# Setup and attention prologue reordered: gate-row matmuls spread over the peeled transpose groups, second query projection moved before the first row maxima

A Trainium2 kernel in raw Bass, reviewed for correctness before it was run.

## The reference

~~~python
import numpy as np
import jax
import jax.numpy as jnp
def _softmax(x, axis=-1):
    return jax.nn.softmax(x, axis=axis)
def _gelu(x):
    return jax.nn.gelu(x, approximate=True)
def _silu(x):
    return jax.nn.silu(x)
def _sigmoid(x):
    return jax.nn.sigmoid(x)
def _layernorm(x, axis=-1, eps=1e-05):
    m = jnp.mean(x, axis=axis, keepdims=True)
    v = jnp.var(x, axis=axis, keepdims=True)
    return (x - m) / jnp.sqrt(v + eps)
def _scatter_add(tgt, idx, src, axis=0):
    return tgt.at[idx].add(src)
def _segment_sum(src, seg, n):
    return jax.ops.segment_sum(src, seg, n)
kernel_name = 'mk_adaln_d1_jaxref_r8_15ef0c'
def setup_inputs(seed: int=0):
    np.random.seed(seed)
    _w = jnp.asarray
    def _L0_attn_setup():
        import jax, jax.numpy as jnp
        import numpy as np
        B, L, E = (4, 256, 128)
        H, DK = (16, 64)
        key = jax.random.key(seed)
        k1, k2, k3, k4, k5 = jax.random.split(key, 5)
        s_in = 1.0 / np.sqrt(E)
        s_fc = 1.0 / np.sqrt(H * DK)
        return {'X': jax.random.normal(k1, (B, L, E), dtype=jnp.float32), 'W_qkv': jax.random.uniform(k2, (E, 3 * H * DK), minval=-s_in, maxval=s_in, dtype=jnp.float32), 'b_qkv': jax.random.uniform(k3, (3 * H * DK,), minval=-s_in, maxval=s_in, dtype=jnp.float32), 'W_fc': jax.random.uniform(k4, (H * DK, E), minval=-s_fc, maxval=s_fc, dtype=jnp.float32), 'b_fc': jax.random.uniform(k5, (E,), minval=-s_fc, maxval=s_fc, dtype=jnp.float32)}
    _L0_attn_in = _L0_attn_setup()
    def _L0_ffn_setup():
        import jax, jax.numpy as jnp
        import numpy as np
        EPS_LN = 1e-05
        EPS_GATE = 1e-08
        def layer_norm(x, gamma, beta):
            mu = jnp.mean(x, axis=-1, keepdims=True)
            var = jnp.mean(jnp.square(x - mu), axis=-1, keepdims=True)
            return (x - mu) * jax.lax.rsqrt(var + EPS_LN) * gamma + beta
        key = jax.random.key(seed)
        ks = jax.random.split(key, 8)
        B, S, D, E, H = (4, 512, 128, 4, 256)
        s_in = 1.0 / np.sqrt(D)
        s_h = 1.0 / np.sqrt(H)
        return {'h': jax.random.normal(ks[0], (B, S, D), dtype=jnp.float32), 'router_w': jax.random.uniform(ks[1], (E, D), jnp.float32, -s_in, s_in), 'rn_g': jnp.ones((D,), jnp.float32), 'rn_b': jnp.zeros((D,), jnp.float32), 'w1': jax.random.uniform(ks[2], (E, D, H), jnp.float32, -s_in, s_in), 'ln_g': jnp.ones((E, H), jnp.float32), 'ln_b': jnp.zeros((E, H), jnp.float32), 'w2': jax.random.uniform(ks[3], (E, H, D), jnp.float32, -s_h, s_h), 'on_g': jnp.ones((D,), jnp.float32), 'on_b': jnp.zeros((D,), jnp.float32)}
    _L0_ffn_in = _L0_ffn_setup()
    _L0_c = _w((lambda *s: np.random.randn(*s).astype(np.float32) * 0.05)(4, 128))
    _L0_wmod = _w((lambda *s: np.random.randn(*s).astype(np.float32) * 0.05)(128, 6 * 128) * 128 ** (-0.5))
    _d = {'L0_attn_X': _L0_attn_in['X'], 'L0_attn_W_qkv': _L0_attn_in['W_qkv'], 'L0_attn_b_qkv': _L0_attn_in['b_qkv'], 'L0_attn_W_fc': _L0_attn_in['W_fc'], 'L0_attn_b_fc': _L0_attn_in['b_fc'], 'L0_ffn_router_w': _L0_ffn_in['router_w'], 'L0_ffn_rn_g': _L0_ffn_in['rn_g'], 'L0_ffn_rn_b': _L0_ffn_in['rn_b'], 'L0_ffn_w1': _L0_ffn_in['w1'], 'L0_ffn_ln_g': _L0_ffn_in['ln_g'], 'L0_ffn_ln_b': _L0_ffn_in['ln_b'], 'L0_ffn_w2': _L0_ffn_in['w2'], 'L0_ffn_on_g': _L0_ffn_in['on_g'], 'L0_ffn_on_b': _L0_ffn_in['on_b'], 'L0_c': _L0_c, 'L0_wmod': _L0_wmod}
    _x0 = _d['L0_attn_X']
    _d['L0_attn_X'] = jax.random.normal(jax.random.fold_in(jax.random.key(seed), 1), (4, 1024, 128), dtype=_x0.dtype)
    del _x0
    return _d
def reference(L0_attn_X, L0_attn_W_qkv, L0_attn_b_qkv, L0_attn_W_fc, L0_attn_b_fc, L0_ffn_router_w, L0_ffn_rn_g, L0_ffn_rn_b, L0_ffn_w1, L0_ffn_ln_g, L0_ffn_ln_b, L0_ffn_w2, L0_ffn_on_g, L0_ffn_on_b, L0_c, L0_wmod):
    def _L0_attn_ref(X, W_qkv, b_qkv, W_fc, b_fc):
        import jax, jax.numpy as jnp
        import numpy as np
        B, L, E = (4, 256, 128)
        H, DK = (16, 64)
        b, l, _ = X.shape
        qkv = X @ W_qkv + b_qkv
        qkv = qkv.reshape(b, l, H, 3 * DK).transpose(0, 2, 1, 3)
        Q, K, V = jnp.split(qkv, 3, axis=-1)
        scores = jnp.einsum('bhqd,bhkd->bhqk', Q, K) / np.sqrt(DK).astype(np.float32)
        attn = jax.nn.softmax(scores, axis=-1)
        out = jnp.einsum('bhqk,bhkv->bhqv', attn, V)
        out = out.transpose(0, 2, 1, 3).reshape(b, l, H * DK)
        return out @ W_fc + b_fc
    def _L0_ffn_ref(h, router_w, rn_g, rn_b, w1, ln_g, ln_b, w2, on_g, on_b):
        import jax, jax.numpy as jnp
        import numpy as np
        EPS_LN = 1e-05
        EPS_GATE = 1e-08
        def layer_norm(x, gamma, beta):
            mu = jnp.mean(x, axis=-1, keepdims=True)
            var = jnp.mean(jnp.square(x - mu), axis=-1, keepdims=True)
            return (x - mu) * jax.lax.rsqrt(var + EPS_LN) * gamma + beta
        D = h.shape[-1]
        h_norm = layer_norm(h, rn_g, rn_b)
        g = jax.nn.softmax(jnp.einsum('bsd,ed->bse', h_norm, router_w), axis=-1)
        top2_w, top2_idx = jax.lax.top_k(g, 2)
        top2_w = top2_w / (jnp.sum(top2_w, axis=-1, keepdims=True) + EPS_GATE)
        hid = jnp.einsum('bsd,edh->bseh', h, w1)
        hid = jax.nn.relu(layer_norm(hid, ln_g, ln_b))
        expert_out = jnp.einsum('bseh,ehd->bsed', hid, w2)
        idx = jnp.broadcast_to(top2_idx[..., None], top2_idx.shape + (D,))
        top2_out = jnp.take_along_axis(expert_out, idx, axis=-2)
        out = jnp.sum(top2_out * top2_w[..., None], axis=-2)
        return layer_norm(out, on_g, on_b)
    x = L0_attn_X
    mod = (_silu(L0_c) @ L0_wmod).reshape(L0_c.shape[0], 6, 1, -1)
    sa, ca, ga, sb, cb, gb = (mod[:, 0], mod[:, 1], mod[:, 2], mod[:, 3], mod[:, 4], mod[:, 5])
    ga = (2 * (ga >= 0) - 1) * jnp.maximum(jnp.abs(ga), 0.25)
    gb = (2 * (gb >= 0) - 1) * jnp.maximum(jnp.abs(gb), 0.25)
    h = _layernorm(x, axis=-1) * (1 + ca) + sa
    x = x + ga * _L0_attn_ref(h, L0_attn_W_qkv, L0_attn_b_qkv, L0_attn_W_fc, L0_attn_b_fc)
    h = _layernorm(x, axis=-1) * (1 + cb) + sb
    x = x + gb * _L0_ffn_ref(h, L0_ffn_router_w, L0_ffn_rn_g, L0_ffn_rn_b, L0_ffn_w1, L0_ffn_ln_g, L0_ffn_ln_b, L0_ffn_w2, L0_ffn_on_g, L0_ffn_on_b)
    return x
_drawn_inputs = setup_inputs
def setup_inputs(seed=0):
    import zlib
    import numpy as np
    out = dict(_drawn_inputs(seed))
    spreads = {'L0_ffn_rn_g': (1.0, 0.542),
     'L0_ffn_rn_b': (0.0, 0.306),
     'L0_ffn_ln_g': (1.0, 0.6),
     'L0_ffn_ln_b': (0.0, 1.017),
     'L0_ffn_on_g': (1.0, 0.6),
     'L0_ffn_on_b': (0.0, 0.963)}
    factors = {'L0_attn_W_qkv': 8.0,
     'L0_attn_b_qkv': 3.848,
     'L0_attn_W_fc': 4.353,
     'L0_attn_b_fc': 29.484}
    for name, (base, spread) in spreads.items():
        noise = np.random.default_rng([zlib.crc32(name.encode()), seed]).standard_normal(out[name].shape)
        drawn = base * np.exp(spread * noise) if base else spread * noise
        out[name] = jnp.asarray(drawn.astype(out[name].dtype))
    for name, factor in factors.items():
        out[name] = (out[name] * factor).astype(out[name].dtype)
    return out
~~~

## The kernel before

This version passed the check below.

Parts that the change does not touch are left out, as marked.

~~~python
from contextlib import ExitStack
import concourse.bass as bass
from concourse import mybir
F32 = mybir.dt.float32
F32R = mybir.dt.float32r
ACT = mybir.ActivationFunctionType
ALU = mybir.AluOpType
AX = mybir.AxisListType.X
P = 128
EPS = 1e-5
EPS_GATE = 1e-8
GUARD = 0.25
ds = bass.ds
def flat(ap):
    return ap.rearrange("p a b -> p (a b)")
def wait(eng, sem, value):
    if not isinstance(value, int) or value > 0:
        eng.wait_ge(sem, value)
def run_pairs(eng, count, body, first=None, last=None):
    if first:
        first()
    body(0, 0)
# ... lines 23 to 36 left out
def build(nc, X, W_qkv, b_qkv, W_fc, b_fc, router_w, rn_g, rn_b, w1, ln_g, ln_b, w2, on_g, on_b, c, wmod, out):
    B, L, E = X.shape
    HD = W_fc.shape[0]
    DK = 64
    H = HD // DK
    assert E == P and L == 1024 and H == 16 and B == 4
    with ExitStack() as ctx:
# ... lines 44 to 48 left out
        def sb(name, shape, dt=F32):
            return ctx.enter_context(nc.sbuf_tensor(name, shape, dt))
# ... lines 51 to 63 left out
        g.x_in = ctx.enter_context(nc.semaphore("x_in"))
        with ExitStack() as two:
            g.hT_hi = two.enter_context(nc.sbuf_tensor("hT_hi", [P, B * L], F32R))
            g.hT_lo = two.enter_context(nc.sbuf_tensor("hT_lo", [P, B * L], F32R))
# ... lines 68 to 70 left out
C_LNG, C_LNB, C_RNG, C_RNB, C_BFC, C_RW, C_C, C_BQ, C_BK, C_BV = 0, 8, 16, 17, 18, 19, 23, 27, 35, 43
N_VEC = 51
def setup_stage(nc, g):
    b_qkv, b_fc, router_w, rn_g, rn_b, ln_g, ln_b, on_g, on_b, c, wmod = g.small
    B, L = g.B, g.L
    GROUPS = B * L // 512
    with ExitStack() as ctx:
        def sb(name, shape, dt=F32):
            return ctx.enter_context(nc.sbuf_tensor(name, shape, dt))
        def sem(name):
            return ctx.enter_context(nc.semaphore(name))
# ... lines 82 to 88 left out
        TILES = 4 * GROUPS
# ... lines 90 to 95 left out
        ps_a = ctx.enter_context(nc.psum_tensor("ps_a", [P, 512], F32))
        ps_m = ctx.enter_context(nc.psum_tensor("ps_m", [P, B, 512], F32))
        ps_x = ctx.enter_context(nc.psum_tensor("ps_x", [P, 2, 512], F32))
        ps_b = ctx.enter_context(nc.psum_tensor("ps_b", [P, 512], F32))
# ... lines 100 to 103 left out
        s_v = sem("s_v")
        s_mod, s_modrep, s_onrep, s_bv, s_silu, s_modT = (sem("s_mod"), sem("s_modrep"), sem("s_onrep"), sem("s_bv"),
                                                          sem("s_silu"), sem("s_modT"))
        s_st, s_mv, s_sd, s_rs, s_xn, s_xt = sem("s_st"), sem("s_mv"), sem("s_sd"), sem("s_rs"), sem("s_xn"), sem("s_xt")
        s_h, s_hi, s_lo = sem("s_h"), sem("s_hi"), sem("s_lo")
        xv = g.X.rearrange("b l e -> (b l) e").rearrange("(t p) e -> p t e", p=P)
        N_ROW_DMAS = 15
        block = ctx.enter_context(nc.Block())
        @block.sync
        def _(sp):
            for b in range(B):
                sp.dma_start(x[:, 8 * b:8 * b + 8, :], xv[:, 8 * b:8 * b + 8, :]).then_inc(s_x[b], 16)
            sp.dma_start(wm[:, :], wmod).then_inc(s_wm, 16)
            sp.dma_start(wfc[:, :, :], g.W_fc.rearrange("(k p) e -> p k e", p=P)).then_inc(s_wfc, 16)
        @block.gpsimd
        def _(pool):
            nc.gpsimd.memset(g.ident[:, :], 0.0).then_inc(s_id, 1)
            nc.gpsimd.memset(g.ones[:, :], 1.0).then_inc(s_const, 1)
            nc.gpsimd.memset(g.eps[:, :], EPS).then_inc(s_const, 1)
            pool.wait_ge(s_id, 1)
# ... lines 124 to 132 left out
        def _(act):
            A = nc.scalar
            act.dma_start(rows[C_LNG:C_LNG + 8, :], ln_g.rearrange("e (a h) -> (e a) h", h=P)).then_inc(s_rows, 16)
            act.dma_start(rows[C_LNB:C_LNB + 8, :], ln_b.rearrange("e (a h) -> (e a) h", h=P)).then_inc(s_rows, 16)
            act.dma_start(rows[C_RNG:C_RNG + 1, :], rn_g.rearrange("(a h) -> a h", a=1)).then_inc(s_rows, 16)
            act.dma_start(rows[C_RNB:C_RNB + 1, :], rn_b.rearrange("(a h) -> a h", a=1)).then_inc(s_rows, 16)
            act.dma_start(rows[C_BFC:C_BFC + 1, :], b_fc.rearrange("(a h) -> a h", a=1)).then_inc(s_rows, 16)
            act.dma_start(rows[C_RW:C_RW + 4, :], router_w).then_inc(s_rows, 16)
            act.dma_start(rows[C_C:C_C + 4, :], c).then_inc(s_rows, 16)
            bv = b_qkv.rearrange("(p h t d) -> t p h d", h=2, t=3, d=64)
            for col, t in ((C_BQ, 0), (C_BK, 1), (C_BV, 2)):
                for hh in range(2):
                    act.dma_start(rows[col:col + 8, 64 * hh:64 * hh + 64], bv[t, :, hh, :]).then_inc(s_rows, 16)
            act.dma_start(on_row[0:1, 0:P], on_g.rearrange("(a h) -> a h", a=1)).then_inc(s_rows, 16)
            act.dma_start(on_row[0:1, P:2 * P], on_b.rearrange("(a h) -> a h", a=1)).then_inc(s_rows, 16)
            act.wait_ge(s_vecT, 1)
            A.activation(silu[:, 0, :], g.vecT[:, C_C:C_C + 4], ACT.Exp, scale=-1.0).then_inc(s_exp, 1)
            A.activation(flat(g.on_rep[:, :, :]), ps_a[:, 256:512], ACT.Copy).then_inc(s_onrep, 1)
            act.wait_ge(s_modrep, 1)
            act.wait_ge(s_const, 2)
            A.activation(g.mod_rep[:, 1, :, :], ps_m[:, :, 0:P], ACT.Copy)
            A.activation(g.mod_rep[:, 0, :, :], ps_m[:, :, P:2 * P], ACT.Identity, bias=g.ones[:, 0:1])
            A.activation(g.mod_rep[:, 2, :, :], ps_m[:, :, 2 * P:3 * P], ACT.Copy)
            act.wait_ge(s_mv, 1)
            A.activation(sd[:, :], mv[:, :, 1], ACT.Sqrt, bias=g.eps[:, 0:1]).then_inc(s_sd, 1)
            act.wait_ge(s_modT, 1)
            for n in range(GROUPS):
                cols, b = slice(n * 512, n * 512 + 512), n * 512 // L
                act.wait_ge(s_xt, n + 1)
                A.activation(g.hT[:, cols], ps_x[:, n % 2, :], ACT.Identity, scale=g.modT[:, 1, b:b + 1],
                             bias=g.modT[:, 0, b:b + 1]).then_inc(s_h, 1)
                act.wait_ge(s_h, n + 1)
                A.activation(g.hT_hi[:, cols], g.hT[:, cols], ACT.Copy).then_inc(s_hi, 1)
        @block.vector
        def _(dve):
            done = [0]
            def link(ins):
                done[0] += 1
                ins.then_inc(s_v, 1)
                dve.wait_ge(s_v, done[0])
            V = nc.vector
            def token_stats(b):
                dve.wait_ge(s_x[b], 16)
                for t in range(8 * b, 8 * b + 8):
                    last = V.bn_stats(st[:, t, :], x[:, t, :])
                last.then_inc(s_st, 1)
            token_stats(0)
            token_stats(1)
            dve.wait_ge(s_vec, 1)
            V.tensor_copy(g.vecT[:, 0:N_VEC], ps_a[:, 0:N_VEC]).then_inc(s_vecT, 1)
            token_stats(2)
            dve.wait_ge(s_vecT, 1)
# ... lines 185 to 187 left out
            link(V.tensor_tensor(silu[:, 3, :], silu[:, 2, :], g.vecT[:, C_C:C_C + 4], ALU.mult))
            V.tensor_copy(silu_rep[:, :, :], silu[:, 3, :].unsqueeze(2).to_broadcast([P, B, P])).then_inc(s_silu, 1)
            token_stats(3)
            dve.wait_ge(s_st, B)
# ... lines 192 to 212 left out
            link(V.tensor_scalar(tmpT[:, 2, :], ga, 0.0, 2.0, ALU.is_ge, ALU.mult))
            link(V.scalar_tensor_tensor(g.gaT[:, :], tmpT[:, 2, :], 1.0, tmpT[:, 1, :], op0=ALU.subtract, op1=ALU.mult))
            dve.wait_ge(s_bv, 1)
            link(V.tensor_tensor(tmpT[:, 3, 0:1], ps_b[:, 64:65], g.vecT[:, C_BFC:C_BFC + 1], ALU.add))
            V.tensor_scalar(g.gacT[:, :], g.gaT[:, :], tmpT[:, 3, 0:1], None, ALU.mult)
        @block.tensor
        def _(pe):
            T = nc.tensor
            pe.wait_ge(s_id, 2)
            pe.wait_ge(s_const, 2)
            pe.wait_ge(s_rows, 16 * N_ROW_DMAS)
            T.matmul(ps_a[:, 256:512], g.ones[0:1, :], on_row[0:1, :], start=True, stop=True)
            T.transpose(ps_a[:, 0:N_VEC], rows[0:N_VEC, :], g.ident[0:N_VEC, 0:N_VEC]).then_inc(s_vec, 1)
            pe.wait_ge(s_wm, 16)
            pe.wait_ge(s_silu, 1)
            for k in range(6):
                last = T.matmul(ps_b[:, 4 * k:4 * k + 4], wm[:, k * P:(k + 1) * P], silu[:, 3, :], start=True, stop=True)
            last.then_inc(s_mod, 1)
            for b in range(B):
                last = T.matmul(ps_m[:, b, 0:3 * P], silu_rep[:, b, :], wm[:, 3 * P:6 * P], start=True, stop=True)
            last.then_inc(s_modrep, 1)
            def body(n, u):
                pe.wait_ge(s_xn, n + 1)
                wait(pe, s_h, n - 1)
                for i in range(4):
                    last = T.transpose(ps_x[:, u, i * P:(i + 1) * P], xn[:, u, i, :], g.ident[:, :])
                last.then_inc(s_xt, 1)
            run_pairs(pe, GROUPS, body)
            pe.wait_ge(s_wfc, 16)
            pe.wait_ge(s_modT, 1)
            for k in range(8):
                last = T.matmul(ps_b[:, 64:65], wfc[:, k, :], g.vecT[:, C_BV + k:C_BV + k + 1],
                                start=(k == 0), stop=(k == 7))
            last.then_inc(s_bv, 1)
def attention_stage(nc, g):
    B, L, H = g.B, g.L, g.H
    NP = B * H // 2
    PAIRS = H // 2
    SCALE = 0.125
    with ExitStack() as ctx:
        def sb(name, shape, dt=F32):
            return ctx.enter_context(nc.sbuf_tensor(name, shape, dt))
        def psum(name, shape):
            return ctx.enter_context(nc.psum_tensor(name, shape, F32))
        def sem(name):
            return ctx.enter_context(nc.semaphore(name))
        QA = sb("QA", [P, 2, 2, L], F32R)
        QB = sb("QB", [P, 2, 2, L], F32R)
        KA = sb("KA", [P, 2, 2, L], F32R)
        KB = sb("KB", [P, 2, 2, L], F32R)
        V = sb("V", [P, 2, 8, P])
        PR = sb("PR", [P, 8, 2, 512])
        ACC = sb("ACC", [P, 2, 2, 512])
        Wraw = sb("Wraw", [P, 2, 2, 3, 64])
        Whi = sb("Whi", [P, 2, 2, 64], F32R)
        Wlo = sb("Wlo", [P, 2, 2, 64], F32R)
        bias = sb("bias", [P, 2, 2])
        Wfc = sb("Wfc", [P, 2, P])
        hcur = sb("hcur", [P, L])
        raw = sb("raw", [P, 2, 512])
        SUM = sb("SUM", [P, 512])
        O = sb("O", [P, 512])
        NMH = sb("NMH", [P, 2, 2, 4, 2])
        NM = sb("NM", [P, 2, 2, 4])
# ... lines 277 to 279 left out
        ps_o = psum("ps_o", [P, 2, 512])
        ps_w2 = psum("ps_w2", [P, 2, 512])
        s_init = sem("a_init")
        s_gb = sem("a_gate_rows")
# ... lines 284 to 302 left out
                i = s - 6
                return 1, 0, i // 4, i % 4
            i = s - 14
            return 1, 1, i // 4, i % 4
        UNITS = {0: ("k", 1, 0), 1: ("k", 1, 1), 2: ("sums", -1, 1), 3: ("q", 1, 0),
                 6: ("rows", 0, 1), 7: ("v", 1, 0), 8: ("q", 1, 1), 9: ("fc", -1, 1),
                 10: ("sums", 0, 0), 11: ("v", 1, 1), 14: ("rows", 1, 0), 15: ("fc", 0, 0)}
        INVERT = {2: (-1, 1, (0,)), 4: (-1, 1, (1,)), 5: (-1, 1, (2,)), 7: (-1, 1, (3,)),
                  10: (0, 0, (0,)), 11: (0, 0, (1,)), 12: (0, 0, (2,)), 13: (0, 0, (3,))}
        LAST_ON_POOL = 6
        ORDER = sorted(UNITS)
        def unit_at(n, s):
            if s not in UNITS:
                return None
            kind, d, ch = UNITS[s]
            if isinstance(n, int) and not 0 <= n + d < NP:
                return None
            return kind, n + d, ch
        FIRST_UNITS = [("k", 0), ("k", 1), ("q", 0), ("v", 0), ("v", 1), ("rows", 0), ("q", 1)]
        def unit_u(s, u):
            return u if UNITS[s][1] == 0 else 1 - u
        def raw_count(kind, m, ch):
            return 4 * m + (2 if kind == "q" else 0) + ch + 1
        def has(n):
            return not isinstance(n, int) or 0 <= n < NP
        def batch_cols(m, ch):
            b = m // PAIRS
            return ds(b * L + ch * 512, 512) if not isinstance(b, int) else slice(b * L + ch * 512, b * L + ch * 512 + 512)
        def col(base, m):
            p = m % PAIRS
            return ds(p + base, 1) if not isinstance(p, int) else slice(base + p, base + p + 1)
        def half(h):
            return slice(64 * h, 64 * h + 64)
        def other(h):
            return slice(64 - 64 * h, 128 - 64 * h)
        def run(eng, pair, first, last=None):
            run_pairs(eng, NP, pair, first, last)
        block = ctx.enter_context(nc.Block())
        @block.sync
        def _(sp):
            def load_w(m, u):
                wait(sp, v_proj, 2 * m - 2)
                p = m % PAIRS
                src = wqkv[:, p:p + 1, :, :, :] if isinstance(p, int) else wqkv[:, ds(p, 1), :, :, :]
                sp.dma_start(Wraw[:, u, :, :, :], src).then_inc(wraw_in[u], 16)
            def load_h(m):
                wait(sp, v_proj, 2 * m)
                b = m // PAIRS
                src = g.hT[:, b * L:(b + 1) * L] if isinstance(b, int) else g.hT[:, ds(b * L, L)]
                sp.dma_start(hcur[:, :], src).then_inc(hcur_in, 16)
            def load_fc(m, u):
                wait(sp, fc_mm, 2 * m - 2)
                p = m % PAIRS
                src = wfc_v[:, p:p + 1, :] if isinstance(p, int) else wfc_v[:, ds(p, 1), :]
                sp.dma_start(Wfc[:, u:u + 1, :], src).then_inc(wfc_in[u], 16)
            def dup_k(m, u, ch):
# ... lines 359 to 394 left out
        def _(pool):
            G = nc.gpsimd
# ... lines 397 to 424 left out
        def _(act):
            A = nc.scalar
            def split_w(m, u):
# ... lines 428 to 433 left out
                last.then_inc(w_hi, 1)
            def unit(kind, m, u, ch, ps_w):
                q = slice(ch * 512, ch * 512 + 512)
                if kind in "qk":
# ... lines 438 to 441 left out
                    else:
                        act.wait_ge(k_lo, 2 * m + ch + 1)
                    A.activation(raw[:, ch, :], ps_w, ACT.Identity, bias=bias[:, u, ty:ty + 1]).then_inc(raw_in, 1)
                    act.wait_ge(raw_in, raw_count(kind, m, ch))
                    for h in range(2):
                        last = A.activation(X[half(h), u, h, q], raw[half(h), ch, :], ACT.Copy)
                    last.then_inc(hi, 1)
                elif kind == "v":
                    act.wait_ge(v_proj, 2 * m + ch + 1)
                    A.activation(flat(V[:, u, 4 * ch:4 * ch + 4, :]), ps_w, ACT.Copy).then_inc(v_copied, 1)
                elif kind == "sums":
                    act.wait_ge(sums_mm, 2 * m + ch + 1)
                    wait(act, o_norm, 2 * m + ch)
                    A.activation(SUM[:, :], ps_w, ACT.Copy).then_inc(sums_in, 1)
            def first():
                split_w(0, 0)
# ... lines 458 to 461 left out
            def copy_o(n, ch):
                act.wait_ge(pv_done, 16 * n + 8 * ch + 8)
                wait(act, fc_mm, 2 * n + ch)
                A.activation(O[:, :], ps_o[:, ch, :], ACT.Copy).then_inc(o_copied, 1)
            def pair(n, u):
                for s in range(16):
# ... lines 468 to 475 left out
                    if x and x[0] not in ("rows", "fc"):
                        unit(x[0], x[1], unit_u(s, u), x[2], ps_w2[:, ORDER.index(s) % 2, :])
                    if s == 10:
                        copy_o(n, 0)
# ... lines 480 to 483 left out
            def last():
                copy_o(NP - 1, 1)
                unit("sums", NP - 1, 1, 1, ps_w2[:, 0, :])
            run(act, pair, first, last)
        @block.vector
        def _(dve):
            D = nc.vector
# ... lines 491 to 495 left out
            def reduce_max(m, ch, h, i, count, banks=ps_mx):
                if h == 0 and i == 0:
                    wait(dve, mx_both, 2 * m + ch - 1)
                for kc in range(2):
                    dve.wait_ge(mx_done, 2 * count - 1 + kc)
                    D.tensor_reduce(NMH[:, ch, h, i, kc:kc + 1], banks[:, kc, :], AX, ALU.max, negate=True).then_inc(mx_red, 1)
                if h == 1 and i == 3:
                    dve.wait_ge(mx_red, 2 * count)
                    wait(dve, rows_t, 2 * m + ch - 1)
                    D.tensor_tensor(NM[:, ch, :, :], NMH[:, ch, :, :, 0], NMH[:, ch, :, :, 1], ALU.min).then_inc(mx_both, 1)
            def unit(kind, m, u, ch, ps_w):
                q = slice(ch * 512, ch * 512 + 512)
                if kind == "k":
# ... lines 509 to 512 left out
                elif kind == "q":
# ... lines 514 to 516 left out
                    last.then_inc(q_lo, 1)
                elif kind == "rows":
                    dve.wait_ge(rows_t, 2 * m + ch + 1)
                    for h in range(2):
                        top = slice(64 - 64 * h, 68 - 64 * h)
                        rows = ps_w[top, h * P:(h + 1) * P].unsqueeze(1).to_broadcast([4, 4, P])
                        last = D.tensor_tensor(QB[top, u, h, q].rearrange("p (i q) -> p i q", i=4), rows, mask[top, :, :], ALU.mult)
                    last.then_inc(neg_rows, 1)
                elif kind == "fc":
                    dve.wait_ge(fc_mm, 2 * m + ch + 1)
                    wait(dve, fc_added, 2 * m + ch)
                    cols = batch_cols(m, ch)
                    D.tensor_tensor(g.attnT[:, cols], g.attnT[:, cols], ps_w, ALU.add).then_inc(fc_added, 1)
            def invert(m, ch, part):
                q = slice(part * P, part * P + P)
                dve.wait_ge(sums_in, 2 * m + ch + 1)
                D.reciprocal(SUM[:, q], SUM[:, q]).then_inc(recip, 1)
                if part == 3:
                    dve.wait_ge(recip, 4 * (2 * m + ch + 1))
                    dve.wait_ge(o_copied, 2 * m + ch + 1)
                    D.tensor_tensor(O[:, :], O[:, :], SUM[:, :], ALU.mult).then_inc(o_norm, 1)
            def first():
                split_w(0, 0)
                for kind, ch in FIRST_UNITS[:3]:
                    unit(kind, 0, 0, ch, None)
                for i in range(8):
                    reduce_max(0, 0, i // 4, i % 4, i + 1, (ps_mx, ps_s)[i % 2])
                dve.wait_ge(s_mask, 3)
                dve.wait_ge(s_init, 4)
                unit("rows", 0, 0, 0, ps_w2[:, 1, :])
                unit("q", 0, 0, 1, None)
                for i in range(2):
                    reduce_max(0, 1, i // 4, i % 4, i + 9)
                split_w(1, 1)
            def pair(n, u):
                for s in range(16):
                    d, ch, h, i = place(s)
                    if has(n + d):
                        reduce_max(n + d, ch, h, i, 16 * n + s + 11)
                    x = unit_at(n, s)
                    if x:
                        unit(x[0], x[1], unit_u(s, u), x[2], ps_w2[:, ORDER.index(s) % 2, :])
                    if s in INVERT and has(n + INVERT[s][0]):
                        for part in INVERT[s][2]:
                            invert(n + INVERT[s][0], INVERT[s][1], part)
                    if s == 10 and has(n + 2):
                        split_w(n + 2, u)
                    if isinstance(n, int) and n == 1 and s in range(3, 9):
                        gate_rows(s - 3)
            def gate_rows(step):
                gb, t = g.mod_rep[:, 2, :, :], g.mod_rep[:, 3, :, :]
                if step:
                    dve.wait_ge(s_gb, step)
# ... lines 570 to 577 left out
                elif step == 4:
                    ins = D.tensor_tensor(gb, t, g.on_rep[:, 0:1, :].to_broadcast([P, B, P]), ALU.mult)
                else:
                    ins = D.tensor_tensor(t, t, g.on_rep[:, 1:2, :].to_broadcast([P, B, P]), ALU.mult)
                ins.then_inc(s_gb, 1)
            def last():
# ... lines 584 to 587 left out
                for part in range(4):
                    invert(NP - 1, 1, part)
                unit("fc", NP - 1, 1, 1, ps_w2[:, 1, :])
            run(dve, pair, first, last)
        @block.tensor
        def _(pe):
            T = nc.tensor
            def unit(kind, m, u, ch, ps_w):
                q = slice(ch * 512, ch * 512 + 512)
                if kind in "qk":
                    ty = 0 if kind == "q" else 1
                    pe.wait_ge(w_lo, m + 1)
                    hi, lo = g.hT_hi[:, batch_cols(m, ch)], g.hT_lo[:, batch_cols(m, ch)]
                    wh, wl = flat(Whi[:, ty, :, :]), flat(Wlo[:, ty, :, :])
                    T.matmul(ps_w[:, :], wh, hi, start=True, stop=False)
                    T.matmul(ps_w[:, :], wl, hi, start=False, stop=False)
                    T.matmul(ps_w[:, :], wh, lo, start=False, stop=True).then_inc(q_proj if kind == "q" else k_proj, 1)
                elif kind == "v":
                    pe.wait_ge(hcur_in, 16 * (m + 1))
# ... lines 607 to 612 left out
                elif kind == "rows":
                    for h in range(2):
                        last = T.matmul(ps_w[64 - 64 * h:68 - 64 * h, h * P:(h + 1) * P], NM[:, ch, h, :], g.ident[:, :],
                                        start=True, stop=True)
                    last.then_inc(rows_t, 1)
                elif kind == "sums":
                    pe.wait_ge(added, 14 * m + 7 * ch + 7)
                    for h in range(2):
                        last = T.matmul(ps_w[half(h), :], g.ones[:, 0:64], ACC[:, ch, h, :], start=True, stop=True)
                    last.then_inc(sums_mm, 1)
                elif kind == "fc":
                    pe.wait_ge(o_norm, 2 * m + ch + 1)
                    pe.wait_ge(wfc_in[u], 16 * (m // 2 + 1))
                    T.matmul(ps_w[:, :], Wfc[:, u, :], O[:, :], start=True, stop=True).then_inc(fc_mm, 1)
            def freed(kind, m, ch):
                if kind == "k" or kind == "q":
                    pe.wait_ge(raw_in, raw_count(kind, m, ch))
                else:
                    pe.wait_ge({"v": v_copied, "rows": neg_rows, "sums": sums_in, "fc": fc_added}[kind], 2 * m + ch + 1)
            def max_half(m, u, ch, h, i, kc, count, banks=ps_mx, ahead=0):
                if h == 0 and i == 0 and kc == 0:
# ... lines 634 to 639 left out
                T.matmul(banks[:, kc, :], QA[:, u, h, q:q + P], KA[:, u, h, kc * 512:(kc + 1) * 512],
                         start=True, stop=True).then_inc(mx_done, 1)
            def scores(n, u, s):
                ch, t = divmod(s, 8)
# ... lines 644 to 649 left out
                for h in range(2):
                    wait(pe, exp_done, 32 * n + 2 * s + h - 1)
                    T.matmul(ps_s[:, h, :], KA[:, u, h, k], QA[:, u, h, q], start=True, stop=False)
                    T.matmul(ps_s[:, h, :], KB[:, u, h, k], QB[:, u, h, q], start=False, stop=True).then_inc(scored, 1)
            def times_v(n, u, s):
                ch, t = divmod(s, 8)
                pe.wait_ge(exp_done, 32 * n + 2 * s + 2)
                if t == 0:
                    wait(pe, o_copied, 2 * n + ch - 1)
                    pe.wait_ge(v_copied, 2 * n + 2)
                for h in range(2):
                    last = T.matmul(ps_o[half(h), ch, :], V[:, u, t, half(h)], PR[:, t, h, :], start=(t == 0), stop=(t == 7))
                last.then_inc(pv_done, 1)
            def first():
                for k, (kind, ch) in enumerate(FIRST_UNITS):
                    if k >= 2:
                        freed(FIRST_UNITS[k - 2][0], 0, FIRST_UNITS[k - 2][1])
                    if kind == "rows":
                        for i in range(8):
                            for kc in range(2):
                                max_half(0, 0, 0, i // 4, i % 4, kc, i, (ps_mx, ps_s)[i % 2], 1)
                        pe.wait_ge(mx_both, 1)
                    unit(kind, 0, 0, ch, ps_w2[:, k % 2, :])
                for i in range(2):
                    for kc in range(2):
                        max_half(0, 0, 1, i // 4, i % 4, kc, i + 8)
                freed("rows", 0, 0)
                freed("q", 0, 1)
            def v_of_last_step(n, u, s):
                if s > 0:
                    times_v(n, u, s - 1)
                elif has(n - 1):
                    times_v(n - 1, 1 - u, 15)
            def pair(n, u):
                for s in range(16):
                    d, ch, h, i = place(s)
                    grp = (n + d, u if d == 0 else 1 - u, ch, h, i)
                    scores(n, u, s)
                    if has(n + d):
                        max_half(*grp, 0, 16 * n + s + 10)
                    x = unit_at(n, s)
                    if not x or x[0] == "rows":
                        v_of_last_step(n, u, s)
                    if x:
                        k = ORDER.index(s) - 2
                        before = unit_at(n, ORDER[k]) if k >= 0 else has(n - 1) and unit_at(n - 1, ORDER[k])
                        if before:
                            freed(*before)
                        if x[0] == "rows":
                            pe.wait_ge(mx_both, 2 * x[1] + x[2] + 1)
                        unit(x[0], x[1], unit_u(s, u), x[2], ps_w2[:, ORDER.index(s) % 2, :])
                    if x and x[0] != "rows":
                        v_of_last_step(n, u, s)
                    if has(n + d):
                        max_half(*grp, 1, 16 * n + s + 10)
            def last():
                times_v(NP - 1, 1, 15)
                freed("sums", NP - 1, 0)
                unit("sums", NP - 1, 1, 1, ps_w2[:, 0, :])
                freed("fc", NP - 1, 0)
                unit("fc", NP - 1, 1, 1, ps_w2[:, 1, :])
            run(pe, pair, first, last)
def router_stage(nc, g, f):
    B, L = g.B, g.L
    GROUPS = B * L // 512
    TILES = 4 * GROUPS
    GPB = L // 512
    with ExitStack() as ctx:
        def sb(name, shape, dt=F32):
            return ctx.enter_context(nc.sbuf_tensor(name, shape, dt))
        def sem(name):
            return ctx.enter_context(nc.semaphore(name))
# ... lines 722 to 736 left out
        ps_y = ctx.enter_context(nc.psum_tensor("ps_y", [P, 2, 512], F32))
        ps_n = ctx.enter_context(nc.psum_tensor("ps_n", [P, 2, 512], F32))
        ps_c = ctx.enter_context(nc.psum_tensor("ps_c", [P, 2, 512], F32))
        ps_l = ctx.enter_context(nc.psum_tensor("ps_l", [P, 512], F32))
        ps_v = ctx.enter_context(nc.psum_tensor("ps_v", [P, 512], F32))
# ... lines 742 to 755 left out
        def _(pool):
            G = nc.gpsimd
# ... lines 758 to 776 left out
        def _(act):
            A = nc.scalar
            act.wait_ge(f.s_w, 32)
            A.activation(f.w1_hi[:, :, :], f.w1[:, :, :], ACT.Copy).then_inc(s_w1hi, 1)
            act.wait_ge(s_mv, 1)
            A.activation(sd[:, :], mv[:, :, 1], ACT.Sqrt, bias=g.eps[:, 0:1]).then_inc(s_sd, 1)
            def centred(n):
                act.wait_ge(s_cm, n + 1)
                if n >= 2:
                    act.wait_ge(s_logit, n - 1)
                A.activation(hc[:, n % 2, :], ps_c[:, n % 2, :], ACT.Copy).then_inc(s_hc, 1)
                A.activation(sq[:, n % 2, :], ps_c[:, n % 2, :], ACT.Square).then_inc(s_sq, 1)
            for n in range(GROUPS):
# ... lines 790 to 793 left out
                A.activation(hT[:, n % 2, :], ps_n[:, n % 2, :], ACT.Identity, scale=g.modT[:, 4, n // GPB:n // GPB + 1],
                             bias=g.modT[:, 3, n // GPB:n // GPB + 1]).then_inc(s_hT, 1)
                act.wait_ge(s_hT, n + 1)
                A.activation(f.hT2_hi[:, 512 * n:512 * n + 512], hT[:, n % 2, :], ACT.Copy).then_inc(s_hi, 1)
                if n >= 1:
                    centred(n - 1)
            centred(GROUPS - 1)
            act.wait_ge(s_logit, GROUPS)
            A.activation(sd2[:, :], ps_v[:, 0:TILES], ACT.Sqrt, bias=g.eps[:, 0:1]).then_inc(s_sd2, 1)
            act.wait_ge(s_ex, 1)
            A.activation(f.lg[:, 3, :, :], f.lg[:, 2, :, :], ACT.Exp).then_inc(s_e, 1)
        @block.vector
        def _(dve):
            D = nc.vector
# ... lines 808 to 815 left out
            D.tensor_scalar(g.rw[:, 0:4], g.vecT[:, C_RW:C_RW + 4], g.vecT[:, C_RNG:C_RNG + 1], None, ALU.mult)
            D.tensor_scalar(g.rw[:, 4:8], g.vecT[:, C_RW:C_RW + 4], g.vecT[:, C_RNB:C_RNB + 1], None, ALU.mult).then_inc(s_rw, 1)
            dve.wait_ge(s_sum, 1)
            link(D.tensor_copy(g.rw_sum[:, :], ps_v[:, 64:68]))
# ... lines 820 to 872 left out
        def _(pe):
            T = nc.tensor
# ... lines 875 to 880 left out
            pe.wait_ge(s_rw, 1)
            T.matmul(ps_v[:, 64:68], g.ones[:, :], g.rw[:, 4:8], start=True, stop=True).then_inc(s_sum, 1)
            run_pairs(pe, GROUPS, body)
            pe.wait_ge(s_cen, 3)
            def centring(n, u):
                pe.wait_ge(s_hT, n + 1)
                wait(pe, s_sq, n - 1)
                T.matmul(ps_c[:, u, :], centre[:, :], hT[:, u, :], start=True, stop=True).then_inc(s_cm, 1)
            def logits(n, u):
                pe.wait_ge(s_hc, n + 1)
# ... lines 891 to 910 left out
def experts_stage(nc, g, f):
    B, L = g.B, g.L
    GROUPS = B * L // 512
    GPB = L // 512
    TILES = 4 * GROUPS
    lg, lt, cmp_ = f.lg, f.lt, f.cmp
    with ExitStack() as ctx:
        def sb(name, shape, dt=F32):
            return ctx.enter_context(nc.sbuf_tensor(name, shape, dt))
        def sem(name):
            return ctx.enter_context(nc.semaphore(name))
# ... lines 922 to 942 left out
        ps_h = ctx.enter_context(nc.psum_tensor("ps_h", [P, 2, 4, 256], F32))
        ps_t = ctx.enter_context(nc.psum_tensor("ps_t", [P, 2, 512], F32))
        ps_e = ctx.enter_context(nc.psum_tensor("ps_e", [P, 2, 4, P], F32))
# ... lines 946 to 988 left out
        def _(pool):
            G = nc.gpsimd
# ... lines 991 to 995 left out
            def finish(m, u):
# ... lines 997 to 1001 left out
                pool.wait_ge(n4_done, m + 1)
                G.tensor_tensor(t4[:, :, :], n4[:, :, :], g.mod_rep[:, 2, at(b, 1), :].to_broadcast([P, 4, P]), ALU.mult).then_inc(t4_done, 1)
                pool.wait_ge(t4_done, m + 1)
                G.tensor_tensor(t5[:, :, :], t4[:, :, :], g.mod_rep[:, 3, at(b, 1), :].to_broadcast([P, 4, P]), ALU.add).then_inc(t5_done, 1)
                pool.wait_ge(t5_done, m + 1)
                wait(pool, stored, 16 * m)
# ... lines 1008 to 1010 left out
        def _(act):
            A = nc.scalar
# ... lines 1013 to 1025 left out
            def body(n, u):
                for i in range(4):
# ... lines 1028 to 1035 left out
                    if has(n):
                        k = 4 * n + i
                        act.wait_ge(aggr, k + 1)
                        wait(act, inv, k - 1)
                        A.activation(sd3[:, i % 2, :], mv3[:, i % 2, :, 1], ACT.Sqrt, bias=g.eps[:, 0:1]).then_inc(root, 1)
            def root_of_output(m):
                act.wait_ge(aggr4, m + 1)
                wait(act, inv4, m)
                A.activation(sd4[:, :], mv4[:, :, 1], ACT.Sqrt, bias=g.eps[:, 0:1]).then_inc(root4, 1)
            run(act, body)
            root_of_output(GROUPS - 1)
        @block.vector
        def _(dve):
            D = nc.vector
# ... lines 1050 to 1085 left out
            def gated_sum(m, u, i, experts):
                for e in experts:
                    gate = f.gate[:, at(4 * m + i, 1), e]
                    if e == 0:
                        dve.wait_ge(outs, 4 * m + i + 1)
                        if i == 0:
                            wait(dve, c4_done, m - 1)
                        D.tensor_scalar(o[:, u, i, :], ps_e[:, i % 2, e, :], gate, None, ALU.mult).then_inc(gated, 1)
                    else:
                        dve.wait_ge(gated, 16 * m + 4 * i + e)
# ... lines 1096 to 1110 left out
            def finish_last(m):
# ... lines 1112 to 1116 left out
                dve.wait_ge(last_done, 1)
                D.tensor_tensor(last_o, last_o, g.mod_rep[:, 2, b:b + 1, :].to_broadcast([P, 4, P]), ALU.mult).then_inc(last_done, 1)
                dve.wait_ge(last_done, 2)
                D.tensor_tensor(last_o, last_o, g.mod_rep[:, 3, b:b + 1, :].to_broadcast([P, 4, P]), ALU.add).then_inc(last_done, 1)
                dve.wait_ge(last_done, 3)
                D.tensor_tensor(last_o, last_o, f.x2[:, 4 * m:4 * m + 4, :], ALU.add).then_inc(last_done, 1)
# ... lines 1123 to 1172 left out
        def _(pe):
            T = nc.tensor
# ... lines 1175 to 1214 left out
def ffn_stage(nc, g):
    B, L = g.B, g.L
    TILES = B * L // P
    with ExitStack() as ctx:
        f = Shared()
        def sb(name, shape, dt=F32):
            return ctx.enter_context(nc.sbuf_tensor(name, shape, dt))
# ... lines 1222 to 1233 left out
        f.s_w = ctx.enter_context(nc.semaphore("w_in"))
        router_stage(nc, g, f)
        experts_stage(nc, g, f)
_INS = ['L0_attn_X', 'L0_attn_W_qkv', 'L0_attn_b_qkv', 'L0_attn_W_fc', 'L0_attn_b_fc', 'L0_ffn_router_w', 'L0_ffn_rn_g',
        'L0_ffn_rn_b', 'L0_ffn_w1', 'L0_ffn_ln_g', 'L0_ffn_ln_b', 'L0_ffn_w2', 'L0_ffn_on_g', 'L0_ffn_on_b', 'L0_c', 'L0_wmod']
def kernel(**inputs):
# ... lines 1240 to 1244 left out
    for name in _INS:
        a = np.ascontiguousarray(inputs[name])
        arrays[f"in_{name}"] = a
        args.append(nc.dram_tensor(f"in_{name}", a.shape, mybir.dt.from_np(a.dtype), kind="ExternalInput").ap())
    args.append(nc.dram_tensor("out_0", inputs['L0_attn_X'].shape, F32, kind="ExternalOutput").ap())
# ... lines 1250 to 1253 left out
~~~

## The change

The change shortens the critical path at the start of the kernel. In setup, the four matmuls that replicate the modulation rows leave the front of the TensorE stream and are issued one each after transpose groups 0, 1, 6 and 7, and ScalarE evacuates them after its hT loop. In the attention prologue, the second query chunk is projected before the first row maxima and the rows unit. TensorE and ScalarE then have work while the first query and key chunks are being prepared. The PSUM bank of the rows unit and the VectorE order follow the new list.

~~~diff
--- before.py
+++ after.py
@@ -147,13 +147,9 @@
             act.dma_start(on_row[0:1, P:2 * P], on_b.rearrange("(a h) -> a h", a=1)).then_inc(s_rows, 16)
             act.wait_ge(s_vecT, 1)
             A.activation(silu[:, 0, :], g.vecT[:, C_C:C_C + 4], ACT.Exp, scale=-1.0).then_inc(s_exp, 1)
             A.activation(flat(g.on_rep[:, :, :]), ps_a[:, 256:512], ACT.Copy).then_inc(s_onrep, 1)
-            act.wait_ge(s_modrep, 1)
             act.wait_ge(s_const, 2)
-            A.activation(g.mod_rep[:, 1, :, :], ps_m[:, :, 0:P], ACT.Copy)
-            A.activation(g.mod_rep[:, 0, :, :], ps_m[:, :, P:2 * P], ACT.Identity, bias=g.ones[:, 0:1])
-            A.activation(g.mod_rep[:, 2, :, :], ps_m[:, :, 2 * P:3 * P], ACT.Copy)
             act.wait_ge(s_mv, 1)
             A.activation(sd[:, :], mv[:, :, 1], ACT.Sqrt, bias=g.eps[:, 0:1]).then_inc(s_sd, 1)
             act.wait_ge(s_modT, 1)
             for n in range(GROUPS):
@@ -162,8 +158,12 @@
                 A.activation(g.hT[:, cols], ps_x[:, n % 2, :], ACT.Identity, scale=g.modT[:, 1, b:b + 1],
                              bias=g.modT[:, 0, b:b + 1]).then_inc(s_h, 1)
                 act.wait_ge(s_h, n + 1)
                 A.activation(g.hT_hi[:, cols], g.hT[:, cols], ACT.Copy).then_inc(s_hi, 1)
+            act.wait_ge(s_modrep, B)
+            A.activation(g.mod_rep[:, 1, :, :], ps_m[:, :, 0:P], ACT.Copy)
+            A.activation(g.mod_rep[:, 0, :, :], ps_m[:, :, P:2 * P], ACT.Identity, bias=g.ones[:, 0:1])
+            A.activation(g.mod_rep[:, 2, :, :], ps_m[:, :, 2 * P:3 * P], ACT.Copy)
         @block.vector
         def _(dve):
             done = [0]
             def link(ins):
@@ -227,17 +227,17 @@
             pe.wait_ge(s_silu, 1)
             for k in range(6):
                 last = T.matmul(ps_b[:, 4 * k:4 * k + 4], wm[:, k * P:(k + 1) * P], silu[:, 3, :], start=True, stop=True)
             last.then_inc(s_mod, 1)
-            for b in range(B):
-                last = T.matmul(ps_m[:, b, 0:3 * P], silu_rep[:, b, :], wm[:, 3 * P:6 * P], start=True, stop=True)
-            last.then_inc(s_modrep, 1)
             def body(n, u):
                 pe.wait_ge(s_xn, n + 1)
                 wait(pe, s_h, n - 1)
                 for i in range(4):
                     last = T.transpose(ps_x[:, u, i * P:(i + 1) * P], xn[:, u, i, :], g.ident[:, :])
                 last.then_inc(s_xt, 1)
+                if isinstance(n, int):
+                    b = n if n < 2 else n - GROUPS + B
+                    T.matmul(ps_m[:, b, 0:3 * P], silu_rep[:, b, :], wm[:, 3 * P:6 * P], start=True, stop=True).then_inc(s_modrep, 1)
             run_pairs(pe, GROUPS, body)
             pe.wait_ge(s_wfc, 16)
             pe.wait_ge(s_modT, 1)
             for k in range(8):
@@ -317,9 +317,9 @@
             kind, d, ch = UNITS[s]
             if isinstance(n, int) and not 0 <= n + d < NP:
                 return None
             return kind, n + d, ch
-        FIRST_UNITS = [("k", 0), ("k", 1), ("q", 0), ("v", 0), ("v", 1), ("rows", 0), ("q", 1)]
+        FIRST_UNITS = [("k", 0), ("k", 1), ("q", 0), ("v", 0), ("v", 1), ("q", 1), ("rows", 0)]
         def unit_u(s, u):
             return u if UNITS[s][1] == 0 else 1 - u
         def raw_count(kind, m, ch):
             return 4 * m + (2 if kind == "q" else 0) + ch + 1
@@ -536,16 +536,16 @@
                     dve.wait_ge(o_copied, 2 * m + ch + 1)
                     D.tensor_tensor(O[:, :], O[:, :], SUM[:, :], ALU.mult).then_inc(o_norm, 1)
             def first():
                 split_w(0, 0)
-                for kind, ch in FIRST_UNITS[:3]:
-                    unit(kind, 0, 0, ch, None)
+                for kind, ch in FIRST_UNITS:
+                    if kind in "kq":
+                        unit(kind, 0, 0, ch, None)
                 for i in range(8):
                     reduce_max(0, 0, i // 4, i % 4, i + 1, (ps_mx, ps_s)[i % 2])
                 dve.wait_ge(s_mask, 3)
                 dve.wait_ge(s_init, 4)
-                unit("rows", 0, 0, 0, ps_w2[:, 1, :])
-                unit("q", 0, 0, 1, None)
+                unit("rows", 0, 0, 0, ps_w2[:, 0, :])
                 for i in range(2):
                     reduce_max(0, 1, i // 4, i % 4, i + 9)
                 split_w(1, 1)
             def pair(n, u):
@@ -672,10 +672,10 @@
                     unit(kind, 0, 0, ch, ps_w2[:, k % 2, :])
                 for i in range(2):
                     for kc in range(2):
                         max_half(0, 0, 1, i // 4, i % 4, kc, i + 8)
+                freed("q", 0, 1)
                 freed("rows", 0, 0)
-                freed("q", 0, 1)
             def v_of_last_step(n, u, s):
                 if s > 0:
                     times_v(n, u, s - 1)
                 elif has(n - 1):
~~~

## The check

The check is the build for the chip, then a run in the instruction-level simulator with its race detector on. The run must end, and the outputs must be finite and agree with the reference within bounds. The ways it can end:

A. it passes
B. a data race: two accesses to the same memory (SBUF, PSUM or DRAM) that nothing orders, a PSUM bank conflict among them
C. a semaphore race: a wait that different increments can meet, or an increment or clear that is not ordered with a wait and can change what the wait sees
D. deadlock or hang: instructions wait on each other for ever, whether the build finds the cycle, the simulator stops, or the run times out
E. NaN or inf turns up in an output or on the way
F. wrong values: finite, but they differ from the reference by more than the check allows
G. a read of memory that was never written or still holds another tile's data, or an access out of bounds
H. the build refuses the kernel: no space, an operand or instruction that the hardware rules do not allow, or a check of the builder such as low-precision accumulation
I. the chip stops the program with an error

## The review, before the run

**Setup, trip count.** `b = n if n < 2 else n - GROUPS + B` with GROUPS = 8 and B = 4 is right only if `run_pairs` passes Python ints for n = 0, 1, 6 and 7.
- Most of its body is hidden, but other callers fix its shape. `gate_rows` needs an int n == 1. `has(n + 2)` is always true for a register n, so the last two trips must be peeled.
- The ints then give b = 0, 1, 2, 3, each once.
- `s_modrep` rises by 1 four times, all from TensorE in order, and ScalarE waits for B = 4. No subset of increments can meet that wait.

**Setup, memory.**
- Each matmul has its own bank of `ps_m`, with `start=True`. ps_a, ps_m, ps_x and ps_b occupy 1+4+2+1 = 8 banks, so no bank is shared with the transposes.
- ScalarE reads ps_m only after all four matmuls.
- `silu_rep` and `wm` are ready through `s_silu` and `s_wm`, both waited before the loop. No visible line rewrites them.
- `act.wait_ge(s_const, 2)` remains, so `g.ones` and `g.eps` stay ordered.
- The mod_rep writes now end the ScalarE stream with no increment. VectorE's `g.gacT` write already ended its stream that way in the passing version, so the block end orders such writes. The visible mod_rep readers are in later blocks.

**Setup, deadlock.** TensorE's transposes need `s_xn` and `s_h`. Neither depends on mod_rep, and ScalarE no longer waits on `s_modrep` before producing `s_sd` or `s_h`. There is no cycle.

**Prologue, banks.** With `k % 2`, the seven units use banks k0:0, k1:1, q0:0, v0:1, v1:0, q1:1, rows:0.
- q1 waits `v_copied >= 1`. rows waits `v_copied >= 2`.
- VectorE's rows unit now reads `ps_w2[:, 0, :]`, which matches.
- ScalarE's loop is hidden. Its four lines fit an enumeration of FIRST_UNITS with `k % 2`, which would give q1 bank 1.
- Pair 0 reuses bank 0 at s=0 and bank 1 at s=1. Both are covered by `freed("q", 0, 1)` (raw_in >= 4) and `freed("rows", 0, 0)` (neg_rows >= 1).

**Prologue, progress.**
- VectorE now finishes q1 before any reduction. q1 needs ScalarE's copy, which needs TensorE's q1. That unit is issued before the maxima and waits only on v0. No cycle.
- `raw[:, 1, :]` is guarded by `k_lo >= 2`, which VectorE's k1 unit supplies earlier.
- The k/q order stays k0, k1, q0, q1, so `raw_count` values 1 to 4 and the `hi` order hold.

**Prologue, overlap.**
- ScalarE writes QA columns 512:1024 while the first maxima read columns 0:512. These are disjoint, and steady state does the same (q1 at s=8, maxima from s=6).
- VectorE's write for q1 now precedes `s_init`. The q0 write already did, on the same partitions, so the pool initialisation must be disjoint from it.
- ps_s is safe before scores because rows still waits `mx_both >= 1`.

**Least trusted place.** The hidden copies that complete Q and K across partition halves (`dup_k` and any query counterpart) and the hidden wait in `max_half` deserve the least trust. Formerly q1 was projected only after TensorE had passed the first maxima's wait. A q1 copy can now be in flight while that wait is pending.

If both query chunks increment one DMA semaphore and the wait asks only for q0's share, q1's increments could meet it. The Trainium skill's page "DMA: Bandwidth & Descriptors" describes this hazard and advises one semaphore per in-flight slot. The author does this visibly with `wraw_in[u]`, `wfc_in[u]` and `s_x[b]`. Per-chunk semaphores, a wait for the total, or a query path through engine counters would make it safe. The visible code does not settle which it is.

**Numerics and build.** Arithmetic, shapes and operand kinds are unchanged.

Chances: A 0.62, B 0.07, C 0.18, D 0.04, E 0.01, F 0.04, G 0.01, H 0.02, I 0.01.

Forecast: A

## The result

The version passed the check.

## Which parts matter

Each of these was run through the same check:

- the change without its part at lines 151 to 155 (from `act.wait_ge(s_modrep, 1)`) of the kernel before: deadlocked ("DeadlockException: Deadlock detected! / simulate(): machine quiescent with 32 timeline(s) still parked — deadlock: /   core 0 I-134: parked on SemWait { wait: SyncWait { sync_type: semaphore, id: 115, ant_name: Some("s_modrep"), wait_mode: sem_ge_imm, wait_value: Some(1), wait_reg: None }, receive_overhead_ns: 4 }")
- the change without its part at lines 166 to 166 (from `@block.vector`) of the kernel before: read memory that it had not written, or went out of bounds ("RuntimeError: Attempt to read data for sbuf tensor mod_rep (id: 14) accessed memory that's uninitialized")
- the change without its part at lines 231 to 240 (from `for b in range(B):`) of the kernel before: deadlocked ("DeadlockException: Deadlock detected! / simulate(): machine quiescent with 8 timeline(s) still parked — deadlock: /   core 0 I-170: parked on SemWait { wait: SyncWait { sync_type: semaphore, id: 115, ant_name: Some("s_modrep"), wait_mode: sem_ge_imm, wait_value: Some(4), wait_reg: None }, receive_overhead_ns: 8 }")

## Why

**Setup, position of the evacuation.** The first matmul into `ps_m` now follows the group 0 transposes, which wait on `pe.wait_ge(s_xn, n + 1)`. ScalarE therefore must not wait on `s_modrep` before its Sqrt increments `s_sd`.
- The run without the part at lines 151 to 155 shows this. In code order ScalarE has `act.wait_ge(s_modrep, 1)` first and the Sqrt later. TensorE has the `s_xn` wait first and the first `s_modrep` increment later.
- The run deadlocked, parked on `s_modrep` with wait_value 1. ScalarE waits for TensorE's increment. TensorE waits for `s_xn`, whose producer is left out. That `s_xn` needs `s_sd` is inferred from the names and fits the deadlock.

**Setup, the count.** Each matmul carries `.then_inc(s_modrep, 1)`, and ScalarE waits for `act.wait_ge(s_modrep, B)`, which is 4.
- The run without the part at lines 231 to 240 keeps the old loop, which increments once. It deadlocked on wait_value Some(4), because the old single increment cannot meet the new wait.
- The formula gives b = 0, 1, 2, 3 for int n = 0, 1, 6, 7. The peeling inside `run_pairs` is left out. The pass shows that at least four increments arrive.
- Had the late wait stayed at 1, `s_xt` would not have covered the rest. Its eighth increment is on the group 7 transposes, which come before that trip's matmul into bank 3. Bank 3 would then be read with nothing ordering it (not run).

**Setup, the data.** Of the three copies, the one into `g.mod_rep[:, 2, :, :]` still has to happen. The run without the part at line 166 failed with "sbuf tensor mod_rep (id: 14) accessed memory that's uninitialized". Their source banks are separate: `ps_a`, `ps_m`, `ps_x` and `ps_b` fill 1 + 4 + 2 + 1 = 8 banks, so the interleaved matmuls never share a bank with the transposes. `act.wait_ge(s_const, 2)` was kept, so the `g.ones` bias is ordered.

**Prologue, banks.** With `ps_w2[:, k % 2, :]`, q1 at k = 5 takes bank 1 and rows at k = 6 takes bank 0.
- TensorE waits for v0's copy before q1 and for v1's copy before rows.
- VectorE's call was changed to `unit("rows", 0, 0, 0, ps_w2[:, 0, :])`. Left at bank 1, it would have read q1's projection as the negated row maxima, which are wrong numbers for the softmax shift (not run).
- Pair 0 reuses bank 0 at s = 0 and bank 1 at s = 1. There `before` is false, so the guard that the visible lines show is the end of `first()`: `freed("q", 0, 1)` waits for `raw_in` of 4, and `freed("rows", 0, 0)` waits for `neg_rows` of 1.

**Prologue, order.** The q and k units still come in the order k0, k1, q0, q1, so `raw_count` values 1 to 4 hold. VectorE now handles q1 before the first reductions, and TensorE issues q1 before the first maxima, so neither engine waits for work that stands later in the other.

**Not settled.** No run left out a prologue part, so that half rests on the full pass and on reading. ScalarE's prologue loop, the waits inside `max_half` and the copies that complete Q and K are left out. The pass with the race detector on shows that no fault was reported there, but not by which line.

## On a chip

The pass shows order and values, and nothing shown measures whether the moved matmuls and projection shorten the run on a chip. The Trainium skill's page "DMA: Bandwidth & Descriptors" says that the up to 16 engines of one DMA finish independently, so any DMA that completes the now earlier q1 copies rests on left-out semaphore lines, which only a chip run would exercise with real completion timing.

## The review in hindsight

The forecast was right. Two steps decided it. One was the count: "`s_modrep` rises by 1 four times, all from TensorE in order, and ScalarE waits for B = 4". The other was the order: "ScalarE no longer waits on `s_modrep` before producing `s_sd` or `s_h`". The runs with the first and third parts left out deadlock when either is undone, so both were the load-bearing points. The bank count for rows and q1 was also worked out with numbers and matches the changed VectorE line.

There is one small flaw. The review says of the q1 unit that it "waits only on v0", but the unit also has `pe.wait_ge(w_lo, m + 1)`. That wait asks for 1, which the k0 unit has already waited for, so the conclusion stands. The suspicion of a shared query semaphore was marked as unsettled by the visible lines, and the check reported nothing there.

## What to carry to other kernels

When a producer moves later in one engine's stream, find every wait on its semaphore and check that none stands before something the producer now needs; here the old early wait, put back with its copies, deadlocked. When one increment becomes several, change the wait's value and the increments together; the old single increment under the new wait of 4 also deadlocked. Moving an evacuation means keeping every copy whose result is read later, since without the late copies `mod_rep` was read uninitialised.
